# A change to a kernel

A Trainium2 kernel in raw Bass. Each change is traced through the code before it is run; then its result is given, and at the end why.

## The inputs

From the reference program:

~~~python
kernel_name = 'mk_hybrid_d1_jaxref_r4_621779'
_drawn_inputs = setup_inputs
def setup_inputs(seed: int=0):
    np.random.seed(seed)
    _w = jnp.asarray
    def _L0_attn_a_setup():
        import jax, jax.numpy as jnp
        import numpy as np
        NUM_HEADS = 16
        HIDDEN = 256
        HEAD_DIM = HIDDEN // NUM_HEADS
        GROUP_SIZE = 64
        def _attention(q, k, v, head_dim):
            scores = jnp.einsum('bghqd,bghkd->bghqk', q, k) / head_dim ** 0.5
            w = jax.nn.softmax(scores, axis=-1)
            return jnp.einsum('bghqk,bghkd->bghqd', w, v)
        key = jax.random.key(seed)
        k1, k2, k3 = jax.random.split(key, 3)
        hidden_states = jax.random.normal(k1, (2, 2048, HIDDEN), dtype=jnp.float32)
        w_qkv = jax.random.normal(k2, (3 * HIDDEN, HIDDEN), dtype=jnp.float32) * 0.02
        b_qkv = jax.random.normal(k3, (3 * HIDDEN,), dtype=jnp.float32) * 0.02
        return {'hidden_states': hidden_states, 'w_qkv': w_qkv, 'b_qkv': b_qkv}
    _L0_attn_a_in = _L0_attn_a_setup()
    def _L0_attn_b_setup():
        import jax, jax.numpy as jnp
        import numpy as np
        HIDDEN = 256
        HEADS = 16
        BATCH = 2
        SEQ = 512
        key = jax.random.key(seed)
        k1, k2, k3 = jax.random.split(key, 3)
        x = jax.random.normal(k1, (BATCH, SEQ, HIDDEN), dtype=jnp.float32)
        w_qkv = jax.random.normal(k2, (3 * HIDDEN, HIDDEN), dtype=jnp.float32)
        w_o = jax.random.normal(k3, (HIDDEN, HIDDEN), dtype=jnp.float32)
        return {'x': x, 'w_qkv': w_qkv, 'w_o': w_o}
    _L0_attn_b_in = _L0_attn_b_setup()
    def _L0_ffn_setup():
        import jax, jax.numpy as jnp
        import numpy as np
        key = jax.random.key(seed)
        k1, k2, k3, k4 = jax.random.split(key, 4)
        B, T, M = (4, 512, 256)
        E, F = (16, 1024)
        x = jax.random.normal(k1, (B, T, M), dtype=jnp.float32) * 0.02
        Wg = jax.random.normal(k2, (M, E), dtype=jnp.float32) * 0.02
        w1 = jax.random.normal(k3, (E, M, F), dtype=jnp.float32) * 0.02
        w2 = jax.random.normal(k4, (E, F, M), dtype=jnp.float32) * 0.02
        return {'x': x, 'Wg': Wg, 'w1': w1, 'w2': w2}
    _L0_ffn_in = _L0_ffn_setup()
    _d = {'L0_attn_a_hidden_states': _L0_attn_a_in['hidden_states'], 'L0_attn_a_w_qkv': _L0_attn_a_in['w_qkv'], 'L0_attn_a_b_qkv': _L0_attn_a_in['b_qkv'], 'L0_attn_b_w_qkv': _L0_attn_b_in['w_qkv'], 'L0_attn_b_w_o': _L0_attn_b_in['w_o'], 'L0_ffn_Wg': _L0_ffn_in['Wg'], 'L0_ffn_w1': _L0_ffn_in['w1'], 'L0_ffn_w2': _L0_ffn_in['w2']}
    _x0 = _d['L0_attn_a_hidden_states']
    _d['L0_attn_a_hidden_states'] = jax.random.normal(jax.random.fold_in(jax.random.key(seed), 1), (16, 1024, 256), dtype=_x0.dtype)
    del _x0
    return _d
def setup_inputs(seed=0):
    import zlib
    import numpy as np
    out = dict(_drawn_inputs(seed))
    spreads = {}
    factors = {}
    for name, (base, spread) in spreads.items():
        noise = np.random.default_rng([zlib.crc32(name.encode()), seed]).standard_normal(out[name].shape)
        drawn = base * np.exp(spread * noise) if base else spread * noise
        out[name] = jnp.asarray(drawn.astype(out[name].dtype))
    for name, factor in factors.items():
        out[name] = (out[name] * factor).astype(out[name].dtype)
    return out
~~~

## The kernel

This version passes the check below. Parts that the changes do not touch are left out, as marked.

~~~python
from contextlib import ExitStack
import concourse.bass as bass
from concourse import mybir
ALU = mybir.AluOpType
ACT = mybir.ActivationFunctionType
AX_X = mybir.AxisListType.X
F32 = mybir.dt.float32
F32R = mybir.dt.float32r
BF16 = mybir.dt.bfloat16
U32 = mybir.dt.uint32
EPS = 1e-5
def tools(nc, ctx, stage):
    own = []
    def sb(name, shape, dt):
        return ctx.enter_context(nc.sbuf_tensor(f"{stage}_{name}", shape, dt))
    def ps(name, shape):
        return ctx.enter_context(nc.psum_tensor(f"{stage}_{name}", shape, F32))
    def sem(name):
        own.append(nc.alloc_semaphore(f"{stage}_{name}"))
        return own[-1]
# ... lines 21 to 25 left out
def row(view, g):
    if isinstance(g, int):
        return view[g]
    letters = "a b c d e"[:2 * (len(view.shape) - 1) - 1]
    return view[bass.ds(g, 1)].rearrange(f"o {letters} -> (o {letters[0]}){letters[1:]}")
def after(eng, sem, value):
    if isinstance(value, int) and value <= 0:
        return
    eng.wait_ge(sem, value)
def groups(eng, n, body, apart=1):
# ... lines 36 to 44 left out
class Seq:
    def __init__(self, eng, sem, per, before=0):
        self.eng, self.sem, self.per, self.before, self.n = eng, sem, per, before, 0
# ... lines 48 to 52 left out
    def wait(self, g):
        self.eng.wait_ge(self.sem, self.before + self.per * g + self.n)
# ... lines 55 to 62 left out
class Shared:
# ... lines 64 to 77 left out
    def settle(self, eng):
        eng.sem_inc(self.settled, 1)
def window_attention_stage(nc, T, x, wT, bias, att, x_by_place):
    N, D = x.shape
    G = 512
    NG = N // G
    H, HD, W = 16, 16, 32
# ... lines 85 to 89 left out
    with ExitStack() as ctx:
        sb, ps, sem = tools(nc, ctx, "a")
# ... lines 92 to 103 left out
        OT = [sb(f"oT{s}", [128, 4, 128], F32) for s in range(2)]
# ... lines 105 to 130 left out
        pv_done, oT_ready, turned = sem("pv_done"), sem("oT_ready"), sem("turned")
# ... lines 132 to 134 left out
        mx_ready, rden_ready = sem("mx_ready"), sem("rden_ready")
# ... lines 136 to 141 left out
        def _(sp):
# ... lines 143 to 145 left out
            sp.dma_start(b_v[:], bias[2 * D:3 * D].rearrange("(o d) -> o d", o=1).broadcast_to([128, D])).then_inc(w_loaded, 16)
            for g in range(2):
                sp.dma_start(X[g][:], xg_[g]).then_inc(x_loaded[g], 16)
            def group(g, s, i):
                if not last_ones(g, 2):
                    sp.wait_ge(xn_ready, g + 1)
                    sp.dma_start(X[s][:], row(xg_, g + 2)).then_inc(x_loaded[s], 16)
                sp.dma_start(row(xb[s], i), row(xv, g)).then_inc(x_copied, 16)
                if not (isinstance(g, int) and g == 0):
                    store(g - 1, 1 - s, i if s == 1 else i - 1)
            def store(g, s, i):
                sp.wait_ge(o_used, 4 * g + 4)
                for a in range(2):
                    sp.dma_start(row(ag[s, a], i), AT[s][:, :, 128 * a:128 * a + 128]).then_inc(att_stored[s], 16)
# ... lines 160 to 165 left out
        def _(pool):
# ... lines 167 to 180 left out
            for s in range(2):
                nc.gpsimd.memset(VA[s][:, :, :, HD:HD + 1], 1.0).then_inc(set_up, 1)
# ... lines 183 to 204 left out
            def add_bias(g, s, i, t):
# ... lines 206 to 210 left out
                nc.gpsimd.tensor_tensor(AT[s][:, t, :].rearrange("p (a j d) -> p j a d", a=2, d=HD), O[t % 2][:].rearrange("p (j a) d -> p j a d", a=2),
                                        b_v[:].rearrange("p (j a d) -> p j a d", a=2, d=HD), ALU.add).then_inc(o_used, 1)
# ... lines 213 to 232 left out
        def _(act):
# ... lines 234 to 239 left out
            def take(g, s, part):
                act.wait_ge(proj_done, 8 * g + part + 1)
# ... lines 242 to 262 left out
            def exps(n, b):
                act.wait_ge(s_shifted, n + 1)
                nc.scalar.activation(PR[b][:], PR[b][:], ACT.Exp, scale=HD ** -0.5).then_inc(p_ready, 1)
# ... lines 266 to 269 left out
            def take_values(n, b):
                act.wait_ge(pv_done, n + 1)
                after(act, turned, n - 1)
                nc.scalar.activation(OT[b][:], psO[:], ACT.Copy).then_inc(oT_ready, 1)
# ... lines 274 to 317 left out
        def _(dve):
# ... lines 319 to 355 left out
            def softmax(n, b):
# ... lines 357 to 362 left out
                nc.vector.tensor_tensor(PR[b][:].rearrange("p (r h) k -> p r h k", r=2), by_half,
                                        maxima.unsqueeze(3).broadcast_to([128, 2, H // 2, W]), ALU.subtract).then_inc(s_shifted, 1)
# ... lines 365 to 369 left out
            def divide(n, b):
                dve.wait_ge(turned, n + 1)
                nc.vector.reciprocal(rden[:].rearrange("p (c h) -> p c h", c=4), psX[:, :, :, HD]).then_inc(rden_ready, 1)
                dve.wait_ge(rden_ready, n + 1)
                after(dve, o_used, n - 1)
                nc.vector.tensor_tensor(O[b][:].rearrange("p (c h) d -> p c h d", c=4), psX[:, :, :, 0:HD],
                                        rden[:].rearrange("p (c h) -> p c h", c=4).unsqueeze(3).broadcast_to([128, 4, 4, HD]), ALU.mult).then_inc(o_ready, 1)
# ... lines 377 to 406 left out
        def _(pe):
# ... lines 408 to 416 left out
            def project(g, part):
# ... lines 418 to 420 left out
                if part < 4:
                    c = (2, 3, 0, 1)[part]
                    cs = slice(128 * c, 128 * c + 128)
                    three_pass(nc, psQ[part % 2][:], [(w_hi[:, k, cs], w_lo[:, k, cs], xhi[:, k, :], xlo[:, k, :]) for k in range(2)]).then_inc(proj_done, 1)
# ... lines 425 to 428 left out
            def scores(g, s, t):
# ... lines 430 to 435 left out
                for c in range(2):
                    for w in range(4):
                        tok = slice(128 * t + 32 * w, 128 * t + 32 * w + 32)
                        for r in range(2):
                            rows = slice(64 * r, 64 * r + 64)
# ... lines 441 to 455 left out
            def turn(n, b):
                pe.wait_ge(oT_ready, n + 1)
                after(pe, o_ready, n)
                for c in range(4):
                    last = nc.tensor.transpose(psX[:, c, :, :], OT[b][:, c, :], T.ident[:])
                last.then_inc(turned, 1)
            transposes(0, 0)
            for part in range(8):
                project(0, part)
            def group(g, s, i):
                for t in range(4):
# ... lines 467 to 471 left out
                    if not (isinstance(g, int) and n < 2):
                        turn(n - 2, t % 2)
                    if t > 0 and not last_ones(g, 1):
                        for part in PARTS[t]:
                            project(g + 1, part)
# ... lines 477 to 486 left out
            turn(4 * NG - 2, 0)
            values(NG - 1, 1, 3)
            turn(4 * NG - 1, 1)
# ... lines 490 to 497 left out
def routing_stage(nc, T, R, stage, x, Wg, att=None, x_out=None):
    N, D = x.shape
# ... lines 500 to 502 left out
    NG = N // G
# ... lines 504 to 506 left out
    assert C % 128 == 0 and N % G == 0 and CH <= 256
# ... lines 508 to 512 left out
    with ExitStack() as ctx:
        sb, ps, sem = tools(nc, ctx, stage)
# ... lines 515 to 552 left out
        rows = sb("rows", [128, 128], F32)
# ... lines 554 to 580 left out
        def _(sp):
# ... lines 582 to 589 left out
            with nc.allow_non_contiguous_dma(reason="256 rows of 16 weights, once"):
# ... lines 591 to 603 left out
        def _(pool):
# ... lines 605 to 610 left out
            nc.gpsimd.iota(rows[:], pattern=[[1, 128]], base=0, channel_multiplier=0, allow_small_or_imprecise_dtypes=True)
            nc.gpsimd.iota(columns[:], pattern=[[128, CE]], base=0, channel_multiplier=0, allow_small_or_imprecise_dtypes=True)
            if att is None:
                nc.gpsimd.iota(tokens[:], pattern=[[128, R.n_tiles]], base=-N, channel_multiplier=1, allow_small_or_imprecise_dtypes=True)
            else:
                nc.gpsimd.iota(tokens[:].rearrange("p (g t) -> p g t", t=TI), pattern=[[G, NG], [1, TI]], base=-N, channel_multiplier=TI,
# ... lines 617 to 630 left out
            def entries(g):
# ... lines 632 to 634 left out
                for v in range(2):
                    nc.gpsimd.tensor_tensor(entry[s][:, :, v], onehot[s][:].unsqueeze(3).broadcast_to([128, TI, E, CE]),
                                            what[s][:, v].unsqueeze(2).broadcast_to([128, TI, E, CE]), ALU.mult).then_inc(entry_ready, 1)
# ... lines 638 to 670 left out
        def _(dve):
# ... lines 672 to 696 left out
            def choose(g, ahead):
                bc = lambda v: v[:].unsqueeze(2).broadcast_to([128, TI, E])
# ... lines 699 to 707 left out
                nc.vector.tensor_tensor(below[:].rearrange("p (j h) e -> p j h e", h=2), by_tile,
                                        halves(mx).unsqueeze(3).broadcast_to([128, TI // 2, 2, E]), ALU.subtract).then_inc(below_ready, 1)
                ahead(1)
                dve.wait_ge(below_ready, g + 1)
                seq.did(nc.vector.scalar_tensor_tensor(out=marks, in0=below[:], scalar=0.0,
                                                       in1=rank_here.unsqueeze(1).broadcast_to([128, TI, E]),
# ... lines 714 to 731 left out
            def encode(g):
                s = g % 2
                wide = lambda v: v.unsqueeze(2).broadcast_to([128, TI, CE])
# ... lines 735 to 737 left out
                nc.vector.reciprocal(share[:], total[:]).then_inc(share_ready, 1)
# ... lines 739 to 747 left out
                nc.vector.tensor_tensor(in_column[:], columns[:].unsqueeze(1).broadcast_to([128, TI, CE]), wide(column[:]), ALU.is_equal)
# ... lines 749 to 754 left out
                nc.vector.tensor_tensor(in_row[s][:], rows[:].unsqueeze(1).broadcast_to([128, TI, 128]),
                                        place_row[:].unsqueeze(2).broadcast_to([128, TI, 128]), ALU.is_equal).then_inc(in_row_ready, 1)
# ... lines 757 to 774 left out
            nc.vector.tensor_scalar(R.index[:], psTable[:, 0].rearrange("p e c -> p (e c)"), float(N), None, ALU.add)
            nc.vector.tensor_copy(R.gate[:], psTable[:, 1].rearrange("p e c -> p (e c)"))
        @block.tensor
        def _(pe):
# ... lines 779 to 801 left out
            def places(g):
                pe.wait_ge(onehot_ready, g + 1)
                after(pe, codes_ready, g)
                part = dict(stop=False, skip_group_check=True)
                hot = onehot[g % 2]
                nc.tensor.matmul(psC[:], earlier[:], hot[:], start=True, **part)
                nc.tensor.matmul(psC[:, 4:8], ones[:], quads[:, 0:1].broadcast_to([128, 4, E]), start=False, **part)
                nc.tensor.matmul(psC[:].rearrange("p (a b c) e -> p a b c e", a=2, b=2)[:, :, 1], ones[:],
                                 pairs[:].rearrange("p (a b) e -> p a b e", a=2)[:, :, 0].unsqueeze(2).broadcast_to([128, 2, 2, E]), start=False, **part)
                nc.tensor.matmul(psC[:].rearrange("p (m c) e -> p m c e", c=2)[:, :, 1], ones[:],
                                 hot[:].rearrange("p (m c) e -> p m c e", c=2)[:, :, 0], start=False, **part)
                nc.tensor.matmul(psC[:], ones[:], counted[g % 2][:].unsqueeze(1).broadcast_to([128, TI, E]),
# ... lines 814 to 832 left out
def expert_stage(nc, T, R, stage, x, w1, w2):
    N = x.shape[0]
    E, D, F = w1.shape
# ... lines 836 to 838 left out
    NG = E * C // G
    NF = F // 128
    with ExitStack() as ctx:
        sb, ps, sem = tools(nc, ctx, stage)
# ... lines 843 to 872 left out
        def load_weights(sp, e):
            sp.dma_start(w1_raw[:], row(w1.rearrange("e (k p) f -> e p k f", p=128), e)).then_inc(w_loaded, 16)
            sp.dma_start(w2_raw[:], row(w2.rearrange("e (f p) d -> e p f d", p=128), e)).then_inc(w_loaded, 16)
        QUARTERS = [(w1_raw, w1_hi, w1_lo, 0), (w1_raw, w1_hi, w1_lo, 1), (w2_raw, w2_hi, w2_lo, 0), (w2_raw, w2_hi, w2_lo, 1)]
        def quarter(w, part):
            return w[:, part, :] if w.shape[1] == 2 else w[:, NF // 2 * part:NF // 2 * (part + 1), :]
        def next_is_there(g, n=1):
            return not (isinstance(g, int) and g + n >= NG)
        def all_groups(eng, body):
            def expert(e, ws, turn):
                body(e * 2, 0, e, ws, 2 * ws, turn)
                body(e * 2 + 1, 1, e, ws, 2 * ws + 1, turn)
            groups(eng, E, expert)
        @block.sync
        def _(sp):
            load_weights(sp, 0)
            def group(g, s, e, ws, q, turn):
# ... lines 890 to 894 left out
        def _(pool):
            def gather(g, q, step=None):
# ... lines 897 to 899 left out
                T.settle(pool)
                after(pool, y_ready, g - 3)
                T.settle(pool)
                for t in range(TI):
                    if step is not None:
                        pool.wait_ge(h_hi_ready, step + t)
                        T.settle(pool)
                    nc.gpsimd.indirect_dma_start(XG[q][:, t, :], None, x, bass.IndirectOffsetOnAxis(ap=index[q][:, t:t + 1], axis=0),
                                                 bounds_check=N - 1, oob_is_err=False).then_inc(gathered[q], 16)
            def scatter(g, s, q):
                pool.wait_ge(y_ready, g + 1)
                T.settle(pool)
                for t in range(TI):
                    nc.gpsimd.indirect_dma_start(x, bass.IndirectOffsetOnAxis(ap=index[q][:, t:t + 1], axis=0), Y[s][:, t, :], None,
                                                 bounds_check=N - 1, oob_is_err=False).then_inc(scattered[s], 16)
            gather(0, 0)
            gather(1, 1)
            def group(g, s, e, ws, q, turn):
# ... lines 918 to 922 left out
            for t in range(TI):
                pool.wait_ge(last_y_ready, t + 1)
                T.settle(pool)
                nc.gpsimd.indirect_dma_start(x, bass.IndirectOffsetOnAxis(ap=index[(NG - 1) % 4][:, t:t + 1], axis=0), Y[1][:, t, :], None,
                                             bounds_check=N - 1, oob_is_err=False).then_inc(scattered[1], 16)
# ... lines 928 to 930 left out
        def _(act):
# ... lines 932 to 938 left out
            def split_w_hi(s, e, c):
# ... lines 940 to 942 left out
                raw, hi, _, part = QUARTERS[c]
                nc.scalar.activation(quarter(hi[s], part), quarter(raw, part), ACT.Copy).then_inc(hi_written, 1)
# ... lines 945 to 950 left out
            def group(g, s, e, ws, q, turn):
# ... lines 952 to 963 left out
        def _(dve):
# ... lines 965 to 967 left out
            def measure(g, q, turn):
                dve.wait_ge(gathered[q], 16 * TI * (turn + 1))
# ... lines 970 to 972 left out
            def gather_statistics(g):
                dve.wait_ge(measured, g + 1)
                after(dve, std_ready, g)
                T.settle(dve)
# ... lines 977 to 979 left out
            def normalise(g, q):
                dve.wait_ge(std_ready, g + 1)
                nc.vector.reciprocal(rstd[:], std[:]).then_inc(rstd_ready, 1)
# ... lines 983 to 990 left out
            def split_w_lo(s, e, c):
                dve.wait_ge(hi_written, 4 * e + c + 1)
                raw, hi, lo, part = QUARTERS[c]
                nc.vector.tensor_tensor(quarter(lo[s], part), quarter(raw, part), quarter(hi[s], part).bitcast(F32),
# ... lines 995 to 1014 left out
            def group(g, s, e, ws, q, turn):
                for f in range(NF):
# ... lines 1017 to 1025 left out
                    if f == 1 and next_is_there(g):
                        measure(g + 1, (q + 1) % 4, turn + 1 if q == 3 else turn)
# ... lines 1028 to 1046 left out
        def _(pe):
# ... lines 1048 to 1054 left out
            def up(g, s, e, ws, f):
# ... lines 1056 to 1060 left out
                fs = slice(128 * f, 128 * f + 128)
                three_pass(nc, psH[f % 2][:, 0:G], [(w1_hi[ws][:, k, fs], w1_lo[ws][:, k, fs], xhi[s][:, k, :], xlo[s][:, k, :])
                                                    for k in range(2)]).then_inc(h_done, 1)
            def down(g, s, e, ws, f):
# ... lines 1065 to 1069 left out
                for t in range(TI):
                    tok = slice(128 * t, 128 * t + 128)
# ... lines 1072 to 1078 left out
            def group(g, s, e, ws, q, turn):
# ... lines 1080 to 1088 left out
def projection_stage(nc, T, stage, x, wT, qk, v):
    N, D = x.shape
    G = 512
# ... lines 1092 to 1098 stand in the diff
        X = [sb(f"x{s}", [128, 4, D], F32) for s in range(2)]
        XN = [sb(f"xn{s}", [128, 4, D], F32) for s in range(2)]
# ... lines 1101 to 1104 left out
        VA = [sb(f"va{s}", [128, H, 4, HD + 1], F32) for s in range(2)]
# ... lines 1106 to 1116 left out
        x_loaded, qkv_stored = [sem(f"x_loaded{s}") for s in range(2)], [sem(f"qkv_stored{s}") for s in range(2)]
# ... lines 1118 to 1125 left out
        def _(sp):
            sp.dma_start(X[0][:], xg_[0, 0]).then_inc(x_loaded[0], 16)
            sp.dma_start(w_raw[:], wT.rearrange("(k p) n -> p k n", p=128)).then_inc(w_loaded, 16)
            sp.dma_start(X[1][:], xg_[1, 0]).then_inc(x_loaded[1], 16)
# ... lines 1130 to 1138 stand in the diff
                if next_is_there(g, 2):
                    sp.wait_ge(xn_ready, g + 1)
                    sp.dma_start(X[s][:], row(xg_[s], i + 1)).then_inc(x_loaded[s], 16)
                if not (isinstance(g, int) and g == 0):
                    store_qkv(g - 1, 1 - s, i if s == 1 else i - 1)
# ... lines 1144 to 1150 stand in the diff
                nc.gpsimd.memset(VA[s][:, :, :, HD:HD + 1], 1.0).then_inc(set_up, 1)
        @block.scalar
        def _(act):
# ... lines 1154 to 1162 left out
            act.wait_ge(w_loaded, 16)
            nc.scalar.activation(w_hi[:], w_raw[:], ACT.Copy).then_inc(w_hi_ready, 1)
# ... lines 1165 to 1171 stand in the diff
                    if c == 2 and next_is_there(g):
                        split_hi(g + 1, 1 - s)
                for c in range(2):
                    act.wait_ge(v_done, 2 * g + c + 1)
                    nc.scalar.activation(VA[s][:, :, 2 * c:2 * c + 2, 0:HD].rearrange("p h t d -> p t h d"),
                                         psV[c][:].rearrange("p t (h d) -> p t h d", h=H), ACT.Copy, scale=D ** -0.5).then_inc(v_ready, 1)
# ... lines 1178 to 1181 left out
        def _(dve):
# ... lines 1183 to 1187 left out
            def gather_statistics(g):
                dve.wait_ge(measured, g + 1)
                after(dve, std_ready, g)
                T.settle(dve)
# ... lines 1192 to 1194 left out
            def normalise(g, s):
                dve.wait_ge(std_ready, g + 1)
                nc.vector.reciprocal(rstd[:], std[:]).then_inc(rstd_ready, 1)
# ... lines 1198 to 1231 left out
        def _(pe):
# ... lines 1233 to 1246 left out
            def group(g, s, i):
# ... lines 1248 to 1254 left out
                for c in range(2):
                    after(pe, v_ready, 2 * g + c - 1)
                    for t in range(2):
                        tok = slice(256 * c + 128 * t, 256 * c + 128 * t + 128)
                        last = three_pass(nc, psV[c][:, t, :], [(xhi[s][:, k, tok], xlo[s][:, k, tok], w_hi[:, k, 2 * D:], w_lo[:, k, 2 * D:])
# ... lines 1260 to 1266 stand in the diff
    H, HD = 16, 16
    PB = H // 2
    NP = B * PB
    KC = S // 128
    QROW, MROW = 48, 50
    NG = 21
# ... lines 1273 to 1281 stand in the diff
        K = [sb(f"k{j}", [128, S], F32R) for j in range(4)]
        V = [sb(f"v{j}", [128, 2, 2, KC // 2, HD + 1], F32) for j in range(4)]
        P = sb("p", [128, 4 * KC, 512], F32)
        best = [sb(f"best{s}", [128, 2, 2, KC], F32) for s in range(2)]
        mx = [sb(f"mx{s}", [128, 2 * KC], F32) for s in range(2)]
        nm = [sb(f"nm{s}", [2 * KC, 128], F32) for s in range(2)]
# ... lines 1288 to 1293 stand in the diff
        end_den = sb("end_den", [128, S], F32)
        oT = [sb(f"ofT{s}", [128, 256], F32) for s in range(2)]
        oT_hi = sb("oT_hi", [128, 2, S], F32R)
        oT_lo = sb("oT_lo", [128, 2, S], F32R)
# ... lines 1298 to 1308 left out
        qk_loaded = [sem(f"qk_loaded{j}") for j in range(4)]
        v_loaded = [sem(f"v_loaded{j}") for j in range(4)]
        max_loaded = [sem(f"max_loaded{j}") for j in range(4)]
        x_loaded = [sem(f"x_loaded{n}") for n in range(PB)]
        y_stored = [sem(f"y_stored{n}") for n in range(PB)]
# ... lines 1314 to 1320 stand in the diff
        xo_hi_ready, xo_lo_ready = sem("xo_hi_ready"), sem("xo_lo_ready")
        values_clear = sem("values_clear")
        wo_done, y_scaled, y_ready = sem("wo_done"), sem("y_scaled"), sem("y_ready")
        block = ctx.enter_context(nc.Block())
# ... lines 1325 to 1331 stand in the diff
            return isinstance(p, int) and p <= 0
        def batches(pair):
# ... lines 1334 to 1344 left out
        def has_turned(pp):
            return not (isinstance(pp, int) and pp < 4)
        def has_out(pp):
            return not (isinstance(pp, int) and pp < 9)
# ... lines 1349 to 1363 stand in the diff
        def _(sp):
            def load_pair(pp, j):
# ... lines 1366 to 1368 left out
            def load_max(pp, j):
                sp.wait_ge(nm_lo_ready, pp + 1)
                for a in range(2):
                    r = 64 * a + QROW
                    sp.dma_start(Q[j][r:r + 1, :].bitcast(F32), nm_hi[j % 2][KC * a:KC * a + KC, :].bitcast(F32)).then_inc(max_loaded[j], 16)
                    sp.dma_start(Q[j][r + 1:r + 2, :].bitcast(F32), nm_lo[j % 2][KC * a:KC * a + KC, :].bitcast(F32)).then_inc(max_loaded[j], 16)
            def load_x(b, n):
                sp.dma_start(X[n][:], row(xb, b)[n]).then_inc(x_loaded[n], 16)
            def store_out(u, b, n):
                if u <= NP - 9:
# ... lines 1379 to 1381 left out
                T.settle(sp)
                sp.dma_start(row(ob, b)[n], Y[n][:]).then_inc(y_stored[n], 16)
                if there(b + 1, B):
                    load_x(b + 1, n)
            def store_values(p):
# ... lines 1387 to 1399 stand in the diff
            sp.dma_start(w_raw[:], woT.rearrange("(k p) n -> p k n", p=128)).then_inc(w_loaded, 16)
            load_max(0, 0)
            for n in range(PB):
                load_x(0, n)
            def pair(pp, pb, b):
                def next_unit():
                    if has_turned(pp):
# ... lines 1407 to 1410 left out
                if there(pp + 3):
                    after(sp, e_done, pp * NG)
                    T.settle(sp)
                    load_queries(sp, pp + 3, (pb + 3) % 4)
                    load_keys(sp, pp + 3, (pb + 3) % 4)
                    after(sp, pv_done, pp * KC)
                    T.settle(sp)
# ... lines 1418 to 1427 stand in the diff
            batches(pair)
            store_values(NP - 1)
            sp.wait_ge(oT_stored, 16 * NP)
            for m in range(4):
                span = slice(256 * m, 256 * m + 256)
                sp.dma_start(end_den[:, span], rows[B - 1, 1, m][:, HD:HD + 1, :].broadcast_to([8, HD, 256])).then_inc(end_loaded[m], 16)
                sp.dma_start(end_raw[:, span], rows[B - 1, 1, m][:, 0:HD, :]).then_inc(end_loaded[m], 16)
            store_out(NP - 9, B - 2, PB - 1)
            for n in range(PB):
# ... lines 1437 to 1442 stand in the diff
                nc.gpsimd.memset(K[j][96:128, :].bitcast(F32), 1.0).then_inc(ones_ready[1], 1)
            def split_max(p, j, turn_before):
# ... lines 1445 to 1447 left out
                T.settle(pool)
                nc.gpsimd.tensor_copy(nm_hi[s][:], nm[s][:]).then_inc(nm_hi_ready, 1)
                pool.wait_ge(nm_hi_ready, p + 1)
# ... lines 1451 to 1457 stand in the diff
                nc.gpsimd.tensor_tensor(oT[slot][:], raw[slot][:], den[slot][:], ALU.mult).then_inc(ofT_ready, 1)
                pool.wait_ge(ofT_ready, u + 1)
                T.settle(pool)
                after(pool, wo_done, PB * (b - 1) + 2 * m + 2)
                T.settle(pool)
                nc.gpsimd.tensor_copy(oT_hi[:, k, span], oT[slot][:]).then_inc(xo_hi_ready, 1)
                pool.wait_ge(xo_hi_ready, u + 1)
                T.settle(pool)
                nc.gpsimd.tensor_tensor(oT_lo[:, k, span], oT[slot][:], oT_hi[:, k, span].bitcast(F32), ALU.subtract).then_inc(xo_lo_ready, 1)
            def add_x(u, b, n):
                pool.wait_ge(x_loaded[n], 16 * b + 16)
                T.settle(pool)
                pool.wait_ge(y_scaled, u + 1)
                T.settle(pool)
                nc.gpsimd.tensor_tensor(Y[n][:], Y[n][:], X[n][:], ALU.add).then_inc(y_ready, 1)
            split_max(0, 0, 0)
            def pair(pp, pb, b):
# ... lines 1475 to 1477 left out
                if there(pp + 1):
                    split_max(pp + 1, (pb + 1) % 4, turn_of(pp, pb, b, -1) + 1 if not first(pp) else 0)
                if has_turned(pp):
# ... lines 1481 to 1483 left out
            add_x(NP - 9, B - 2, PB - 1)
        @block.scalar
        def _(act):
# ... lines 1487 to 1496 left out
            def exps(pp, g):
# ... lines 1498 to 1501 left out
                src = psE[:, 0:2, :] if n == 2 else psE[:, 2:3, :]
                nc.scalar.activation(P[:, u:u + n, :], src, ACT.Exp, scale=HD ** -0.5).then_inc(p_ready, 1)
# ... lines 1504 to 1509 stand in the diff
                after(act, y_stored[n], 16 * b)
                nc.scalar.activation(Y[n][:], bank[:, 0:256], ACT.Copy, scale=OUT_SCALE).then_inc(y_scaled, 1)
            take_max(0, 0)
            def pair(pp, pb, b):
                for g in range(NG):
                    if g == VALUES_AT and not first(pp):
                        take_values(pp - 1)
                    if g == OUT_AT and has_out(pp):
                        u, (ub, n) = out_unit(pp, pb, b)
                        scale_y(u, ub, n, psE[:, 2, :])
                    if g == MAX_AT and there(pp + 1):
# ... lines 1521 to 1523 left out
            take_values(NP - 1)
            scale_y(NP - 9, B - 2, PB - 1, psE[:, 0, :])
# ... lines 1526 to 1530 left out
        def _(dve):
            def maximum(mp, j, qt, h):
                dve.wait_ge(m_done, 16 * mp + 2 * qt + h + 1)
                nc.vector.reduce_max(best[j % 2][:, h, :, qt], psM[h][:], AX_X).then_inc(m_taken, 1)
                if qt == KC - 1 and h == 1:
                    dve.wait_ge(m_taken, 16 * mp + 16)
# ... lines 1537 to 1545 stand in the diff
                nc.vector.reciprocal(end_den[:, span], end_den[:, span]).then_inc(end_rden_ready, 1)
                dve.wait_ge(end_rden_ready, m + 1)
                nc.vector.tensor_tensor(end_raw[:, span], end_raw[:, span], end_den[:, span], ALU.mult).then_inc(end_oT_ready, 1)
            for j in range(4):
                nc.vector.memset(K[j][32:64, :].bitcast(F32), 1.0).then_inc(ones_ready[0], 1)
# ... lines 1551 to 1555 left out
            def pair(pp, pb, b):
                for i in range(KC):
                    mp, j, qt = ahead(pp, pb, i)
# ... lines 1559 to 1566 stand in the diff
                if m < 3:
                    divide_end(m + 1)
                span = slice(256 * m, 256 * m + 256)
# ... lines 1570 to 1577 left out
                                               op0=ALU.mult, op1=ALU.add).then_inc(end_y_ready, 1)
        @block.tensor
# ... lines 1580 to 1586 stand in the diff
                    last = nc.tensor.matmul(psM[h][:, a, :], Q[j][r, 128 * qt:128 * qt + 128], K[j][r, 512 * h:512 * h + 512],
                                            start=True, stop=True)
# ... lines 1589 to 1592 left out
            def scores_by_key(pp, j, turn, g):
                u0, n = GROUPS[g]
                if g == 0:
                    pe.wait_ge(max_loaded[j], (turn + 1) * 64)
                after(pe, p_ready, NG * pp + (g - 1 if g >= 2 else (0 if g == 0 else -1)))
                for u in range(u0, u0 + n):
                    kc, half, a = u // 4, u // 2 % 2, u % 2
                    r = slice(64 * a, 64 * a + MROW)
                    last = nc.tensor.matmul(psE[:, u - u0 if n == 2 else 2, :], K[j][r, 128 * kc:128 * kc + 128],
                                            Q[j][r, 512 * half:512 * half + 512], start=True, stop=True)
                last.then_inc(e_done, 1)
            def values(pp, j, kc, heads=(0, 1)):
                pe.wait_ge(p_ready, NG * pp + HOLDS[4 * kc + 2 + heads[-1]] + 1)
                if kc == 0 and heads[0] == 0:
                    after(pe, oT_ready, pp)
                    pe.wait_ge(v_loaded[j], 16 * (pp // 4) + 16)
                for a in heads:
                    for q in range(4):
                        last = nc.tensor.matmul(psO[32 * q:32 * q + HD + 1, 256 * a:256 * a + 256], V[j][:, kc // 4, a, kc % 4, :],
# ... lines 1612 to 1615 left out
            def project_out(b, n, bank):
# ... lines 1617 to 1623 left out
                tok = slice(128 * n, 128 * n + 128)
# ... lines 1625 to 1632 left out
            def pair(pp, pb, b):
                def query(m, g):
                    mp, mj, qt = ahead(pp, pb, m // 2)
                    if there(mp):
                        scores_by_query(mp, mj, turn_of(pp, pb, b, 1 if m // 2 < KC - LEAD else 2), qt, m % 2,
                                        (GROUPS[g][0] + GROUPS[g][1]) % 2)
                def key(g):
                    if g == OUT_AT and has_out(pp):
                        pe.wait_ge(y_scaled, pp - 8)
                    if g == MAX_AT and there(pp + 1):
                        pe.wait_ge(nm_ready, pp + 2)
                    scores_by_key(pp, pb % 4, turn_of(pp, pb, b, 0), g)
                def last_values(kc, heads=(0, 1)):
                    if not first(pp):
# ... lines 1647 to 1652 left out
                def next_max_rows():
                    pe.wait_ge(p_ready, NG * pp + MAX_AT - 1)
                    if there(pp + 1):
# ... lines 1656 to 1668 left out
            for kc in range(6, KC):
                values(NP - 1, (NP - 1) % 4, kc)
            pe.wait_ge(p_ready, NG * NP)
            project_out(B - 2, PB - 1, psE[:, 0, :])
            for n in range(PB):
                if n == 2:
                    pe.wait_ge(y_scaled, NP - 8)
                after(pe, end_y_ready, n - 2)
                project_out(B - 1, n, psE[:, (n + 1) % 3, :])
def hybrid_kernel(nc, x, wqkv_aT, bqkv_a, wqkv_bT, woT, wg, w1, w2, out):
    N, D = x.shape
    H, S = 16, 1024
    NH = N // S * H
# ... lines 1682 to 1689 stand in the diff
        window_attention_stage(nc, T, x, wqkv_aT, bqkv_a, att, x_by_place)
# ... lines 1691 to 1697 stand in the diff
           L0_ffn_w1, L0_ffn_w2):
    import numpy as np
# ... lines 1700 to 1702 left out
    arrays = {
# ... lines 1704 to 1707 left out
        "woT": np.ascontiguousarray(np.asarray(L0_attn_b_w_o).T),
# ... lines 1709 to 1713 left out
    args = [nc.dram_tensor(f"in_{n}", a.shape, mybir.dt.from_np(a.dtype), kind="ExternalInput").ap() for n, a in arrays.items()]
    out = nc.dram_tensor("out_x", arrays["x"].shape, F32, kind="ExternalOutput").ap()
# ... lines 1716 to 1718 left out
~~~

## The check

Each version is built for the chip and then run in the instruction-level simulator with its race detector on. The run must end, and the outputs must be finite and agree with the reference within bounds. A version can fail by a data race, a semaphore race, a deadlock, NaN or inf, wrong values, a read of memory that it has not written, or a refusal by the build. The simulator fills memory that was never written with NaN and refuses most reads of bytes that still belong to an earlier tile.

## Change 1, to the kernel above

~~~diff
--- before.py
+++ after.py
@@ -1092,7 +1092,7 @@
     NG = N // G
     H, HD = 16, 16
     xg_ = x.rearrange("(b p u t) d -> u b p t d", u=2, p=128, t=4)
-    qkb = qk.rearrange("(b c h) s r d n -> s b c r h d n", c=2, h=H // 2)
+    qkb = qk.rearrange("s r (b h) d n -> s b r (h d) n", h=H)
     vb = v.rearrange("b p s h k w -> s b p h k w")
     with ExitStack() as ctx:
         sb, ps, sem = tools(nc, ctx, stage)
@@ -1130,9 +1130,9 @@
             def store_qkv(g, s, i):
                 sp.wait_ge(qk_lo_ready, 4 * g + 4)
                 for part in range(2):
+                    cs = slice(2 * part, 2 * part + 2)
                     for r, buf in ((2 * part, QKH), (2 * part + 1, QKL)):
-                        for c in range(2):
-                            sp.dma_start(row(qkb[s], i)[c, r], buf[s][:, 2 * part + c, :].bitcast(F32)).then_inc(qkv_stored[s], 16)
+                        sp.dma_start(row(qkb[s], i)[r].rearrange("(c p) n -> p c n", p=128), buf[s][:, cs, :].bitcast(F32)).then_inc(qkv_stored[s], 16)
                 sp.wait_ge(v_ready, 2 * g + 2)
                 sp.dma_start(row(vb[s], i), VA[s][:]).then_inc(qkv_stored[s], 16)
             def group(g, s, i):
@@ -1144,7 +1144,7 @@
             groups(sp, NG, group)
             store_qkv(NG - 1, 1, NG // 2 - 1)
             for s in range(2):
-                sp.wait_ge(qkv_stored[s], 144 * (NG // 2))
+                sp.wait_ge(qkv_stored[s], 80 * (NG // 2))
         @block.gpsimd
         def _(pool):
             for s in range(2):
@@ -1165,7 +1165,7 @@
             split_hi(0, 0)
             deviation(1)
             def group(g, s, i):
-                after(act, qkv_stored[s], 144 * i)
+                after(act, qkv_stored[s], 80 * i)
                 for c in range(4):
                     act.wait_ge(qk_done, 4 * g + c + 1)
                     nc.scalar.activation(QKH[s][:, c, :], psQ[c % 2][:], ACT.Copy, scale=D ** -0.5).then_inc(qk_hi_ready, 1)
@@ -1260,7 +1260,7 @@
                                                                 for k in range(2)])
                     last.then_inc(v_done, 1)
             groups(pe, NG, group)
-def attention_stage(nc, T, stage, x, qk, v, ot, woT, out):
+def attention_stage(nc, T, stage, x, qk, v, ot, rd, woT, out):
     N, D = x.shape
     S = 1024
     B = N // S
@@ -1273,9 +1273,11 @@
     OUT_SCALE = S / float(S - 1) ** 0.5 * S ** -0.5 * D ** -0.5
     xb = x.rearrange("(b p n) d -> b n p d", n=KC, p=128)
     ob = out.rearrange("(b n p) d -> b n p d", n=KC, p=128)
-    qkp = qk.rearrange("(u a) s r d n -> u a (r d) s n", a=2)
+    qkp = qk.rearrange("s r (u a) d n -> u a r d s n", a=2)
     vp = v.rearrange("b p s (u x) k w -> u b p s (x k w)", x=2)
     rows = ot.rearrange("(b k i) a (m w) c -> b k m (i a) w c", k=2, i=4, m=4)
+    inverses = rd.rearrange("x m i n -> x i m n")
+    inverse_rows = rd.rearrange("(b k) m i (a c) -> b k m (i a) c", k=2, a=2)
     with ExitStack() as ctx:
         sb, ps, sem = tools(nc, ctx, stage)
         Q = [sb(f"q{j}", [128, S], F32R) for j in range(4)]
@@ -1288,6 +1290,7 @@
         nm_hi = [sb(f"nm_hi{s}", [2 * KC, 128], F32R) for s in range(2)]
         nm_lo = [sb(f"nm_lo{s}", [2 * KC, 128], F32R) for s in range(2)]
         OT = sb("oT", [128, 512], F32)
+        sums = [sb(f"sums{s}", [128, 16], F32) for s in range(2)]
         raw = [sb(f"raw{s}", [128, 256], F32) for s in range(2)]
         den = [sb(f"den{s}", [128, 256], F32) for s in range(2)]
         end_raw = sb("end_raw", [128, S], F32)
@@ -1314,7 +1317,8 @@
         m_done, m_taken, mx_ready, mT_done = sem("m_done"), sem("m_taken"), sem("mx_ready"), sem("mT_done")
         nm_ready, nm_hi_ready, nm_lo_ready = sem("nm_ready"), sem("nm_hi_ready"), sem("nm_lo_ready")
         e_done, p_ready, pv_done = sem("e_done"), sem("p_ready"), sem("pv_done")
-        oT_ready, oT_stored, rden_ready, ofT_ready = sem("oT_ready"), sem("oT_stored"), sem("rden_ready"), sem("ofT_ready")
+        oT_ready, oT_stored, ofT_ready = sem("oT_ready"), sem("oT_stored"), sem("ofT_ready")
+        sums_moved, rden_ready, rden_stored = sem("sums_moved"), sem("rden_ready"), [sem(f"rden_stored{s}") for s in range(2)]
         unit_loaded = [sem(f"unit_loaded{s}") for s in range(2)]
         end_loaded = [sem(f"end_loaded{m}") for m in range(4)]
         end_rden_ready, end_oT_ready = sem("end_rden_ready"), sem("end_oT_ready")
@@ -1325,7 +1329,7 @@
         GROUPS = [(3 * g // 2, 2) if g % 2 == 0 else ((3 * g + 1) // 2, 1) for g in range(NG)]
         HOLDS = [next(g for g in range(NG) if GROUPS[g][0] + GROUPS[g][1] > u) for u in range(4 * KC)]
         LEAD = 5
-        OUT_AT, MAX_AT, VALUES_AT, INVERT_AT = 1, 13, 3, 12
+        OUT_AT, MAX_AT, VALUES_AT, INVERT_AT = 1, 13, 3, 11
         def there(p, end=NP):
             return not (isinstance(p, int) and p >= end)
         def first(p):
@@ -1349,15 +1353,15 @@
         def load_queries(eng, pp, j):
             for a in range(2):
                 r = 64 * a
-                eng.dma_start(Q[j][r:r + 32, :].bitcast(F32), row(qkp, pp)[a, 0:32]).then_inc(qk_loaded[j], 16)
-                eng.dma_start(Q[j][r + 32:r + 48, :].bitcast(F32), row(qkp, pp)[a, 0:16]).then_inc(qk_loaded[j], 16)
+                for n, kind in enumerate((0, 1, 0)):
+                    eng.dma_start(Q[j][r + 16 * n:r + 16 * n + 16, :].bitcast(F32), row(qkp, pp)[a, kind]).then_inc(qk_loaded[j], 16)
         def load_keys(eng, pp, j):
             for a in range(2):
                 r = 64 * a
                 if pp < 4:
                     eng.wait_ge(ones_ready[a], pp + 1)
-                eng.dma_start(K[j][r:r + 16, :].bitcast(F32), row(qkp, pp)[a, 32:48]).then_inc(qk_loaded[j], 16)
-                eng.dma_start(K[j][r + 16:r + 48, :].bitcast(F32), row(qkp, pp)[a, 32:64]).then_inc(qk_loaded[j], 16)
+                for n, kind in enumerate((2, 2, 3)):
+                    eng.dma_start(K[j][r + 16 * n:r + 16 * n + 16, :].bitcast(F32), row(qkp, pp)[a, kind]).then_inc(qk_loaded[j], 16)
         def load_values(eng, pp, j):
             eng.dma_start(V[j][:].rearrange("p s x k w -> p s (x k w)"), vp[pp % PB, pp // PB]).then_inc(v_loaded[j], 16)
         @block.sync
@@ -1387,13 +1391,24 @@
                 sp.wait_ge(oT_ready, p + 1)
                 T.settle(sp)
                 sp.dma_start(ot[p].rearrange("a r c -> r a c"), OT[:].rearrange("r (a c) -> r a c", a=2)).then_inc(oT_stored, 16)
+                if p < NP - 1:
+                    after(sp, rden_stored[p % 2], 16 * (p // 2))
+                    T.settle(sp)
+                    sp.dma_start(sums[p % 2][:], OT[HD:128:32, :].rearrange("q (w e) -> q w e", e=16)).then_inc(sums_moved, 16)
+            def store_inverses(p):
+                sp.wait_ge(rden_ready, p + 1)
+                T.settle(sp)
+                sp.dma_start(inverses[p // 4, p % 4], sums[p % 2][:]).then_inc(rden_stored[p % 2], 16)
             def load_unit(u, slot, b, k, m, needed):
                 sp.wait_ge(oT_stored, 16 * needed)
                 T.settle(sp)
+                for s in range(2):
+                    sp.wait_ge(rden_stored[s], 8 * needed)
+                    T.settle(sp)
                 after(sp, ofT_ready, u - 1)
                 T.settle(sp)
                 sp.dma_start(raw[slot][:], rows[b, k, m][:, 0:HD, :]).then_inc(unit_loaded[slot], 16)
-                sp.dma_start(den[slot][:], rows[b, k, m][:, HD:HD + 1, :].broadcast_to([8, HD, 256])).then_inc(unit_loaded[slot], 16)
+                sp.dma_start(den[slot][:], inverse_rows[b, k, m].unsqueeze(1).broadcast_to([8, HD, 256])).then_inc(unit_loaded[slot], 16)
             load_queries(sp, 0, 0)
             load_queries(sp, 1, 1)
             load_pair(2, 2)
@@ -1418,10 +1433,12 @@
                     load_values(sp, pp + 3, (pb + 3) % 4)
                 if not first(pp):
                     store_values(pp - 1)
+                if there(pp + 1):
+                    load_max(pp + 1, (pb + 1) % 4)
+                if not first(pp):
+                    store_inverses(pp - 1)
                 if pb % 4 == 0:
                     next_unit()
-                if there(pp + 1):
-                    load_max(pp + 1, (pb + 1) % 4)
                 if has_out(pp):
                     u, (ub, n) = out_unit(pp, pb, b)
                     store_out(u, ub, n)
@@ -1437,6 +1454,8 @@
                 store_out(PB * B - PB + n, B - 1, n)
             for n in range(PB):
                 sp.wait_ge(y_stored[n], 16 * B)
+            for s in range(2):
+                sp.wait_ge(rden_stored[s], 16 * (NP // 2 - s))
         @block.gpsimd
         def _(pool):
             for j in range(4):
@@ -1451,7 +1470,7 @@
                 nc.gpsimd.tensor_tensor(nm_lo[s][:], nm[s][:], nm_hi[s][:].bitcast(F32), ALU.subtract).then_inc(nm_lo_ready, 1)
             def split_out(u, slot, k, m, b):
                 span = slice(256 * m, 256 * m + 256)
-                pool.wait_ge(rden_ready, u + 1)
+                pool.wait_ge(unit_loaded[slot], 32 * (u // 2 + 1))
                 T.settle(pool)
                 after(pool, xo_lo_ready, u - 1)
                 T.settle(pool)
@@ -1504,6 +1523,7 @@
             def take_values(p):
                 act.wait_ge(pv_done, KC * p + KC)
                 after(act, oT_stored, 16 * p)
+                after(act, sums_moved, 16 * p)
                 nc.scalar.activation(OT[:], psO[:], ACT.Copy).then_inc(oT_ready, 1)
             def scale_y(u, b, n, bank):
                 act.wait_ge(wo_done, u + 1)
@@ -1537,9 +1557,9 @@
                     after(dve, mT_done, mp - 1)
                     nc.vector.tensor_tensor(mx[j % 2][:], best[j % 2][:, 0].rearrange("p a q -> p (a q)"),
                                             best[j % 2][:, 1].rearrange("p a q -> p (a q)"), ALU.max).then_inc(mx_ready, 1)
-            def invert(u, slot):
-                dve.wait_ge(unit_loaded[slot], 32 * (u // 2 + 1))
-                nc.vector.reciprocal(den[slot][:], den[slot][:]).then_inc(rden_ready, 1)
+            def invert(p):
+                dve.wait_ge(sums_moved, 16 * (p + 1))
+                nc.vector.reciprocal(sums[p % 2][:], sums[p % 2][:]).then_inc(rden_ready, 1)
             def divide_end(m):
                 span = slice(256 * m, 256 * m + 256)
                 dve.wait_ge(end_loaded[m], 32)
@@ -1559,8 +1579,8 @@
                     for h in range(2):
                         if there(mp):
                             maximum(mp, j, qt, h)
-                        if 2 * i + h == INVERT_AT and has_turned(pp):
-                            invert(pp - 4, pb % 2)
+                        if 2 * i + h == INVERT_AT and not first(pp):
+                            invert(pp - 1)
             batches(pair)
             divide_end(0)
             for m in range(4):
@@ -1580,7 +1600,7 @@
         def _(pe):
             def scores_by_query(mp, j, turn, qt, h, lead=0):
                 if qt == 0 and h == 0:
-                    pe.wait_ge(qk_loaded[j], (turn + 1) * 128)
+                    pe.wait_ge(qk_loaded[j], (turn + 1) * 192)
                 after(pe, m_taken, 16 * mp + 2 * qt + h - 1)
                 for a in (lead, 1 - lead):
                     r = slice(64 * a, 64 * a + QROW)
@@ -1682,8 +1702,8 @@
     def scratch(name, shape, dt=F32):
         return nc.dram_tensor(f"scratch_{name}", shape, dt, kind="Internal").ap()
     att, x1, x_by_place = scratch("att", [N // S, 2, S, D // 2]), scratch("x1", [N, D]), scratch("x_by_place", [N, D])
-    ot = scratch("ot", [NH // 2, 2, 128, 256])
-    qk, v = scratch("qk", [NH, 2, 4, 16, S // 2]), scratch("v", [N // S, 128, 2, H, 4, 17])
+    ot, rd = scratch("ot", [NH // 2, 2, 128, 256]), scratch("rd", [NH // 8, 4, 4, 512])
+    qk, v = scratch("qk", [2, 4, NH, 16, S // 2]), scratch("v", [N // S, 128, 2, H, 4, 17])
     with ExitStack() as ctx:
         T = Shared(nc, ctx)
         R = Router(nc, ctx, N)
@@ -1691,7 +1711,7 @@
         routing_stage(nc, T, R, "r1", x_by_place, wg, att, x1)
         expert_stage(nc, T, R, "e1", x1, w1, w2)
         projection_stage(nc, T, "cp", x1, wqkv_bT, qk, v)
-        attention_stage(nc, T, "at", x1, qk, v, ot, woT, out)
+        attention_stage(nc, T, "at", x1, qk, v, ot, rd, woT, out)
         routing_stage(nc, T, R, "r2", out, wg)
         expert_stage(nc, T, R, "e2", out, w1, w2)
 def kernel(L0_attn_a_hidden_states, L0_attn_a_w_qkv, L0_attn_a_b_qkv, L0_attn_b_w_qkv, L0_attn_b_w_o, L0_ffn_Wg,
~~~

### Trace

1. Hunks in order.
 - `qkb` follows a scratch `qk` of shape [2,4,NH,16,512].
 - `store_qkv` issues one DMA per kind, and the counts go from 144 to 80.
 - `attention_stage` gains `rd`, with views `inverses` and `inverse_rows`; `qkp` is re-viewed.
 - New tiles `sums[2]` [128,16]; new semaphores `sums_moved` and `rden_stored[2]`.
 - `INVERT_AT` goes from 12 to 11.
 - Query and key loads are split by kind.
 - `store_values` also moves denominators to `sums`; `store_inverses` is new; `load_unit` waits on `rden_stored` and reads `rd`.
 - `load_max` moves ahead of `next_unit`; a final drain is added.
 - `split_out` waits on `unit_loaded`; `take_values` gains a wait; `invert` is rewritten; the `qk_loaded` threshold goes from 128 to 192.

2. Does the projection store address the right bytes? `qkb[s]` has dims b, r, (h d), n = 16, 4, 256, 512. With a dynamic index, `row` takes `letters` "a b c" and returns [4,256,512]. `[r].rearrange("(c p) n -> p c n", p=128)` is [128,2,512], equal to `buf[s][:, cs, :]`. Chunk c, partition p is channel 128c+p, so head 8c + p//16, as `(c h)` had it. The bytes agree.

3. Counts: two parts by two buffers is 4 DMAs, plus one for V, so 5 × 16 = 80 per group. `after(act, qkv_stored[s], 80 * i)` with i=1 waits for exactly group 0 of that slot. The last wait is 80·16 = 1280 for 32 groups over two slots. Consistent.

4. Query and key loads. The old flat (r d) gave 0:16 q hi, 16:32 q lo, 32:48 k hi, 48:64 k lo. Q rows were hi, lo, hi; the new kinds are (0,1,0). K rows were hi, hi, lo; now (2,2,3). `qkp` has six dims, so the nine characters "a b c d e" suffice. A source [16,2,512] into a [16,1024] destination has the same element order as before. Six DMAs for each of two heads is 12 × 16 = 192, matching `(turn + 1) * 192`. The rows loaded stop at r+47, below the ones at rows 48 and 49, and both ones waits still precede the K loads.

5. Can `p` be a register, so that `sums[p % 2]` fails? `load_keys` tests `if pp < 4` on the argument `pp + 3` and would otherwise wait for `ones_ready[a]` to reach pp+1, though only four increments exist. `load_values` indexes `vp[pp % PB, pp // PB]` directly. These printed lines need plain integers. The body of `batches` is left out, so a small doubt remains.

6. Denominator move. `OT[HD:128:32, :]` is rows 16, 48, 80, 112, the denominator rows of `psO[32 * q:32 * q + HD + 1`. As [4,32,16] it fills [128,16] at partition 32q+w. Is the stepped partition legal? It stands in dim 0 of a DMA source and the later dims stay in the row, which is what the Trainium skill's DMA page asks for. The destination is a plain [128,16]; `end_den` already takes an [8,16,256] source into 128 partitions. `load_max` already moves SBUF to SBUF between unlike shapes.

7. Store of inverses. `inverses[p // 4, p % 4]` is [4,512], and the linear order 512q + 16w + e gives m=q, n=16w+e. `n` is (a c), as in `OT`. `inverse_rows[b, k, m]` is [8,256] over (i a), broadcast over HD, the same (i a) w order as `rows[b, k, m][:, 0:HD, :]`. So den holds 1/sum where it was formerly inverted after loading, and the product is unchanged.

8. Who orders OT? Act writes OT for p after `oT_stored` 16p and `sums_moved` 16p. For p=0 both skip; for p=5, moves 0..4 have landed; for p=127 it needs 16·127, and moves 0..126 exist because of `if p < NP - 1`. No shortage at the end.

9. Sums slots. p=0 and 1 skip. p=2 waits for `rden_stored[0]` 16, which is inverse 0. The DVE waits for `sums_moved` 16(p+1), and SP issues move p+1 only after `rden_ready` p+1. Hence increments of two moves cannot mix in one wait, the hazard the skill names for DMAs sharing a semaphore. `store_inverses` reads sums after `rden_ready` p+1. Each crossing has a wait.

10. `load_unit`: its `needed` argument is in lines left out. At pair 4, inverses 0..3 have just been issued and `oT_stored` is 16·4, so needed=4 gives 32 on each semaphore: p=0,2 and p=1,3. At pair 6 inverse 4 may be in flight, but SP already observed 32 on slot 0. The largest unit, 123, would want 124, or 992 each, reached by 62 stores. An even `needed` makes 8·needed exact, and the groups of four pairs in `rows` call for that.

11. Final drains: slot 0 stores p=0..126 even, 64; slot 1 stores 1..125 odd, 63. `16 * (NP // 2 - s)` gives 1024 and 1008. The last half batch still uses `end_den` from `ot`, whose row HD is still stored.

12. Deadlock? In pair pp, SP waits for `oT_ready` from act's g=3. This needs PE's last values and `sums_moved` of pp−2, finished in pair pp−1. DVE blocks at 2i+h=11 until move pp−1 lands; it needs nothing SP does later. The pp+1 maxima come at i=0..2, since `m // 2 < KC - LEAD` means i<3, so they precede `invert`. Thus `load_max(pp + 1)` can finish. Queries for pp+2 were issued in pair pp−1.

13. Does moving `next_unit` after `load_max` make a cycle with pool? Pool runs `split_max(pp + 1)` before the `has_turned` part, which waits for `unit_loaded`. So SP's `load_max` wait is met first, then the unit load, then `split_out`. At pair 8, unit 4 is thus delivered without PE reaching pair 9's projection. No cycle shows.

14. Unit buffers: `unit_loaded` 32(u//2+1) covers raw and den. A reload of that slot for u+2 waits for `ofT_ready` u+1, after pool's multiply. Removing DVE from this path loses no wait.

15. Space and rules: `sums` adds 128 bytes a partition and three semaphores. The reciprocal is an fp32 SBUF operand on 128 partitions. Both are ordinary.

16. Weighing: no fault was found. The riskiest access is `sums[p % 2]`, filled by one DMA, inverted in place and stored by another; `after(sp, rden_stored[p % 2], 16 * (p // 2))` closes its reuse and `after(act, sums_moved, 16 * p)` closes OT. The remaining doubts are the hidden `needed` and `batches`. A pass is the forecast.

Verdict before the run: it passes the check (chance of passing: 85 in 100).

### Result

The version passed the check. It also gave the right result on a Trainium2 chip.

## Why change 1 passed

A near version failed with a semaphore race:

~~~text
SemaphoreRace: Pool (I-56831) clears semaphore 153:at_rden_stored0 from 1024 to 0 but is not ordered after these increments of it, which may then land after it:
  SP (I-16623) (incremented it to 1024)
~~~

From that version to this one:

~~~diff
--- before.py
+++ after.py
@@ -1455,4 +1455,6 @@
             for n in range(PB):
                 sp.wait_ge(y_stored[n], 16 * B)
+            for s in range(2):
+                sp.wait_ge(rden_stored[s], 16 * (NP // 2 - s))
         @block.gpsimd
         def _(pool):
~~~

The place that could most easily have broken is the end of `rden_stored`. `store_inverses(p)` runs for p = 0 to 126, so slot 0 receives 64 DMAs (1024) and slot 1 receives 63 (1008). The last printed wait on slot 0 inside the loop is in `store_values(126)`: `16 * (p // 2)` = 1008. `load_unit` asks for `8 * needed`, which is 992 if the largest `needed`, set in left-out lines, is 124. The last half batch reads sums from `ot`, so nothing consumes inverse 126.

Without the added loop, no printed wait covers the increment from 1008 to 1024. The message says exactly this: Pool clears `at_rden_stored0` from 1024 to 0, not ordered after SP's increment to 1024. `sp.wait_ge(y_stored[n], 16 * B)` is on other semaphores, and the Trainium skill's DMA page says that completion is not first-in first-out per issuing engine.

`sp.wait_ge(rden_stored[s], 16 * (NP // 2 - s))` waits for 1024 and 1008, so the clear follows every increment. Slot 1's last 16 (992 to 1008) is likely exposed in the same way; the message does not name it. The rule that a clear must follow all earlier increments comes from the message.

The trace in hindsight. The forecast was right. Step 11 decided the case: it recounts 64 and 63 stores and gets 1024 and 1008, matching the drain. It does not say what the drain prevents, namely an increment still in flight when Pool clears the semaphore, and step 16 names `sums[p % 2]` as riskiest instead. Recounts agree: 80 and 1280 in step 3, 192 in step 4, 128 bytes in step 15. Step 10 assumes `needed`; steps 5 and 13 lean on left-out lines of `batches` and the pool body. The pass settles in the simulator the open doubts about integer `p` and `needed`; the correct chip result agrees.

To carry over. When a change adds a semaphore raised by DMAs, count all its increments and compare the total with the highest value any engine waits for. A last increment by an SP DMA whose data nobody reads still needs a wait before the semaphore is cleared.
